# A change to a kernel

A Trainium2 kernel in raw Bass. Each change is traced through the code before it is run; then its result is given, and at the end why.

## The inputs

From the reference program:

~~~python
kernel_name = 'mk_recurrent_d1_jaxref_r4_60df3b'
~~~

The reference program's inputs, by name, type and shape:

~~~text
L0_attn_x: float32 [8, 512, 256]
L0_attn_w_q: float32 [256, 256]
L0_attn_w_k: float32 [256, 256]
L0_attn_w_v: float32 [256, 256]
L0_ffn_wqkv: float32 [2, 256, 1536]
L0_ffn_q_scale: float32 [2, 64]
L0_ffn_k_scale: float32 [2, 64]
L0_ffn_wo: float32 [2, 512, 256]
L0_ffn_ln_g: float32 [2, 256]
L0_ffn_ln_b: float32 [2, 256]
L0_ffn_w1: float32 [2, 256, 1364]
L0_ffn_b1: float32 [2, 1364]
L0_ffn_w2: float32 [2, 682, 256]
L0_ffn_b2: float32 [2, 256]
~~~

## The kernel

This version passes the check below. Parts that the changes do not touch are left out, as marked.

~~~python
from contextlib import ExitStack
import numpy as np
import concourse.bass as bass
from concourse import mybir
ALU = mybir.AluOpType
ACT = mybir.ActivationFunctionType
AX = mybir.AxisListType
F32 = mybir.dt.float32
F32R = mybir.dt.float32r
BF16 = mybir.dt.bfloat16
P = 128
B, N, D = 8, 512, 256
TT = N // P
KD = D // P
HEADS, DH = 8, 64
INNER = HEADS * DH
# ... lines 17 to 22 left out
LAYERS = 2
PAIRS = HEADS // 2
UNITS = 2 * PAIRS
QK_SCALE = 8.0
EPS = 1e-5
XW = 2 * (N + 4)
# ... lines 29 to 31 left out
def ge(engine, sem, value):
    if not isinstance(value, int) or value > 0:
        engine.wait_ge(sem, value)
def at(ap, i):
    return ap[:, bass.ds(i, 1)]
def x_view(xT, b):
    return xT[:, bass.ds(b, 1), 0:2 * X1].rearrange("p b (k c) -> p (b k) c", k=KD)[:, :, 0:N]
def h_view(xT, b):
# ... lines 40 to 45 stand in the diff
            return ctx.enter_context(nc.sbuf_tensor("w_" + name, shape, dt))
        self.io = io
        self.wq_hi = sb("wq_hi", [P, KD, 3 * INNER], F32R)
# ... lines 49 to 55 stand in the diff
        self.b1raw = sb("b1raw", [P, LAYERS, W1T])
        self.b1col = sb("b1", [P, LAYERS, W1T])
        self.b2col = sb("b2", [P, LAYERS, KD])
# ... lines 59 to 65 stand in the diff
            sp.dma_start(stage[:, k, :], self.io["wqkv"][layer, k * P:(k + 1) * P]).then_inc(self.S[f"wq_in{k}"], 16)
    def load_w1(self, sp, layer, stage):
        w1 = self.io["w1"][layer].rearrange("(k p) n -> p k n", p=P)
        sp.wait_ge(self.S["w1pad"], layer + 1)
        for s in range(2):
            sp.dma_start(stage[:, :, s * HFULL * P:(s + 1) * HFULL * P], w1[:, :, s * HID:s * HID + HFULL * P]).then_inc(self.S["w1_in"], 16)
# ... lines 72 to 78 stand in the diff
    def load_small(self, sp, scl, scls):
        io, small = self.io, self.S["small"]
        sp.dma_start(self.maskT[:, :], io["fmask"]).then_inc(small, 16)
        sp.wait_ge(self.S["b1pad"], 1)
        for l in range(LAYERS):
            sp.dma_start(self.cosT[:, l], io["fcos"]).then_inc(small, 16)
            sp.dma_start(self.sinT[:, l], io["fsin"]).then_inc(small, 16)
            for j, n in enumerate(("q_scale", "k_scale")):
                row = io[n][l:l + 1, :]
                sp.dma_start(scl[:, l, j, :], row.broadcast_to([P, DH])).then_inc(small, 16)
                for s in range(2):
                    sp.dma_start(scls[:, l, j, s * DH // 2:(s + 1) * DH // 2],
                                 row[:, (1 - s) * DH // 2:(2 - s) * DH // 2].broadcast_to([P, DH // 2])).then_inc(small, 16)
            for dst, n in ((self.gcol, "ln_g"), (self.bcol, "ln_b"), (self.b2col, "b2")):
                sp.dma_start(dst[:, l, :], io[n][l].rearrange("(k p) -> p k", p=P), allow_slow_non_contiguous=True).then_inc(small, 16)
            b1 = io["b1"][l]
            for s in range(2):
                full = b1[s * HID:s * HID + HFULL * P].rearrange("(j p) -> p j", p=P)
                sp.dma_start(self.b1raw[:, l, s * HFULL:(s + 1) * HFULL], full, allow_slow_non_contiguous=True).then_inc(small, 16)
                rest = b1[s * HID + HFULL * P:(s + 1) * HID].rearrange("(p j) -> p j", j=1)
                sp.dma_start(self.b1raw[s * GATE0:s * GATE0 + HREM, l, 2 * HFULL:W1T], rest, allow_slow_non_contiguous=True).then_inc(small, 16)
    SMALL = 16 * (1 + LAYERS * (2 + 2 * 3 + 3 + 4))
    def high_wqkv(self, act, layer, stage, k):
        act.wait_ge(self.S[f"wq_in{k}"], 16 * (layer + 1))
        act.activation(self.wq_hi[:, k, :], stage[:, k, :], ACT.Copy).then_inc(self.S["wq_hi"], 1)
    def high_w1(self, act, layer, stage, k):
        act.wait_ge(self.S["w1_in"], 64 * (layer + 1))
        act.wait_ge(self.S["small"], self.SMALL)
        act.activation(self.w1_hi[:, k, :], stage[:, k, :], ACT.Copy, scale=self.gcol[:, layer, k:k + 1]).then_inc(self.S["w1_hi"], 1)
    def low_wqkv(self, dve, layer, stage, k):
        dve.wait_ge(self.S["wq_hi"], KD * layer + k + 1)
        dve.tensor_tensor(self.wq_lo[:, k, :], stage[:, k, :], self.wq_hi[:, k, :].bitcast(F32), ALU.subtract).then_inc(self.S["wq_lo"], 1)
    def low_w1(self, dve, layer, stage, k):
# ... lines 112 to 117 stand in the diff
        for j in range(W1T):
            for k in range(KD):
                last = pe.matmul(ps[:, j:j + 1], stage[:, k, j * P:(j + 1) * P], self.bcol[:, layer, k:k + 1], start=(k == 0), stop=(k == KD - 1))
        last.then_inc(self.S["b1_ps"], 1)
    def b1_columns(self, dve, layer, ps):
        dve.wait_ge(self.S["b1_ps"], layer + 1)
        dve.tensor_tensor(self.b1col[:, layer, :], ps[:, 0:W1T], self.b1raw[:, layer, :], ALU.add).then_inc(self.S["b1_sb"], 1)
def attention_block(nc, outer, io, W, xT, ident, identb, ones, epsc):
    ctx = ExitStack()
    with ctx:
        def sb(name, shape, dt=F32):
            return ctx.enter_context(nc.sbuf_tensor(name, shape, dt))
        def pb(name):
            return ctx.enter_context(nc.psum_tensor(name, [P, 512], F32))
        def sem(name):
            return outer.enter_context(nc.semaphore("a_" + name))
        QKW = 2 * D
        stage_q = sb("aw_stage", [P, KD, 3 * INNER])
        wraw = stage_q[:, 0, :].rearrange("p (k n) -> p k n", k=3 * KD)
        whi = sb("aw_hi", [P, KD, 3 * D], F32R)
# ... lines 138 to 163 left out
        ring = [pb("a_ring0"), pb("a_ring1")]
# ... lines 165 to 173 left out
        S = {n: sem(n) for n in names}
# ... lines 175 to 188 left out
        WS = W.S
        @block.sync
        def _(sp):
            sp.dma_start(x_in[:, :, :], x_v[0]).then_inc(S["x_in0"], 16)
            for j, w in enumerate(("wq", "wk", "wv")):
                if j == 0:
                    sp.dma_start(ident[:, :], io["ident"]).then_inc(S["id_in"], 16)
                sp.dma_start(wraw[:, KD * j:KD * (j + 1), :], io[w].rearrange("(k p) d -> p k d", p=P)).then_inc(S["w_in"], 16)
            sp.dma_start(cosT[:, :, :], io["acos"]).then_inc(S["c_in"], 16)
            sp.dma_start(sinT[:, :, :], io["asin"]).then_inc(S["c_in"], 16)
            sp.dma_start(maskT[:, :], io["amask"]).then_inc(S["c_in"], 16)
            W.load_small(sp, scl, scls)
            W.load_wo(sp, 0)
            sp.wait_ge(WS["w2pad"], 1)
# ... lines 203 to 205 left out
            def step(i, front, back):
                if has_next(i, front):
                    ge(sp, S["xn"], i + 1)
                    sp.dma_start(at(x_in[:, :, :].unsqueeze(1), 0), x_v[bass.ds(i + 1, 1)].rearrange("b p t d -> p b t d")).then_inc(S["x_in0"], 16)
                if back:
                    ge(sp, S["o_sb"], TT * i)
                    sp.dma_start(s_v[bass.ds(i - 1, 1)].rearrange("b p t d -> p b t d"), O[:, :, :].unsqueeze(1)).then_inc(S["out_dma"], 16)
# ... lines 213 to 215 left out
            sp.wait_ge(S["out_dma"], 16 * (B + 1))
        @block.gpsimd
        def _(pool):
            pool.wait_ge(S["c_in"], 48)
            pool.wait_ge(WS["small"], W.SMALL)
            for l in range(LAYERS):
                for tab, s in ((W.cosT, scl), (W.sinT, scls)):
                    rows = tab[:, l].rearrange("p t j d -> p t (j d)")
                    pool.tensor_tensor(rows, rows, s[:, l].rearrange("p j d -> p (j d)").unsqueeze(1).broadcast_to([P, TT, 2 * DH]), ALU.mult).then_inc(WS["tabs"], 1)
            def step(i, front, back):
                if front:
                    for t in range(TT):
# ... lines 228 to 232 left out
                        pool.tensor_tensor(dst[:, :, :, 0], src[:, :, :, 1], tab[:, :, :, 0], ALU.mult).then_inc(S["t2_done"], 1)
                        pool.tensor_tensor(dst[:, :, :, 1], src[:, :, :, 0], tab[:, :, :, 1], ALU.mult).then_inc(S["t2_done"], 1)
            pipeline(pool, step)
        @block.scalar
        def _(act):
            act.preload_act_table_set(NLE)
            def proj(i, t):
                n = TILES * i + t
                ge(act, S["proj_ps"], n + 1)
                if t < TT:
                    ge(act, S["rot_done"], TT * i + t - 1)
                    act.activation(raw[:, t % 2, :], ring[t % 2][:, :], ACT.Copy).then_inc(S["proj_sb"], 1)
                else:
                    act.activation(V[:, t - TT, :], ring[t % 2][:, 0:D], ACT.Copy).then_inc(S["proj_sb"], 1)
# ... lines 247 to 251 left out
            def high(i):
                ge(act, S["xT_ps"], i + 1)
                for k in (1, 0):
                    act.activation(hhi[:, k, :], ring[k][:, :], ACT.Copy).then_inc(S["xT_hi"], 1)
            def copy_x(i):
                ge(act, S["xT_lo"], KD * i + 1)
                act.activation(xT[:, bass.ds(i, 1), X1:X1 + N], ring[1][:, :].unsqueeze(1), ACT.Copy).then_inc(S["xT_sb"], 1)
# ... lines 259 to 263 left out
            def out(i, t):
# ... lines 265 to 268 left out
                act.activation(O[:, t, :], psO[:, 0:D], ACT.Copy, scale=rinv[:, t:t + 1]).then_inc(S["o_sb"], 1)
            def qk_evac(i, t):
                ge(act, S["qkT_ps"], TT * i + t + 1)
                act.activation(QK[:, :, t * P:(t + 1) * P], qkT_bank[t % 2][:, :].rearrange("p (a c) -> p a c", c=P), ACT.Copy).then_inc(S["qkT_sb"], 1)
            def step(i, front, back):
# ... lines 274 to 291 left out
                if not front:
                    W.high_wqkv(act, 0, stage_q, 1)
# ... lines 294 to 304 left out
                    proj(i, 3)
                if back:
                    out(i, 3)
# ... lines 308 to 313 stand in the diff
                    proj(i, TT)
                    qk_evac(i, 2)
                    proj(i, TT + 1)
# ... lines 317 to 321 left out
            for j in range(3):
                act.wait_ge(S["w_tr"], j + 1)
                act.activation(whi[:, :, j * D:(j + 1) * D], w_bank[j][:, :].rearrange("p (k o) -> p k o", k=KD), ACT.Copy,
# ... lines 325 to 327 left out
        def _(dve):
            dve.memset(epsc[:, :], EPS).then_inc(S["consts"], 1)
            dve.memset(ones[:, :], 1.0 / D)
            dve.memset(xT[:, :, X1 - 1], 0.0)
            dve.memset(W.b1raw[:, :, :], 0.0).then_inc(WS["b1pad"], 1)
            dve.memset(W.w2[:, HFULL, :], 0.0).then_inc(WS["w2pad"], 1)
# ... lines 334 to 350 left out
            def low(i):
                ge(dve, S["xT_ps"], i + 1)
                for k in (1, 0):
                    ge(dve, S["xT_hi"], KD * i + KD - k)
                    dve.tensor_tensor(hlo[:, k, :], ring[k][:, :], hhi[:, k, :].bitcast(F32), ALU.subtract).then_inc(S["xT_lo"], 1)
                dve.tensor_copy(xT[:, bass.ds(i, 1), 0:N], ring[0][:, :].unsqueeze(1)).then_inc(S["xT_sb"], 1)
            def rotate(i, t):
                ge(dve, S["proj_sb"], TILES * i + t + 1)
                r = rot[:, t, :].rearrange("p (q d) -> p q d", q=2)
                tab = cosT[:, t, :].unsqueeze(1).broadcast_to([P, 2, D])
                dve.tensor_tensor(r, raw[:, t % 2, :].rearrange("p (q d) -> p q d", q=2), tab, ALU.mult).then_inc(S["t1_done"], 1)
                ge(dve, S["t1_done"], TT * i + t + 1)
                ge(dve, S["t2_done"], 2 * (TT * i + t + 1))
                dve.tensor_tensor(rot[:, t, :], rot[:, t, :], t2[:, t % 2, :], ALU.add).then_inc(S["rot_done"], 1)
            def maxima(i, t):
                n = TT * (i - 1) + t + 1
                ge(dve, S["s_ps"], n)
                dve.tensor_reduce(nb[:, t:t + 1], psS[t % 2][:, 0:(t + 1) * P], AX.X, ALU.max, negate=True).then_inc(S["m_bias"], 1)
# ... lines 369 to 375 left out
            def step(i, front, back):
# ... lines 377 to 380 left out
                else:
                    dve.wait_ge(S["rot_done"], TT * B)
                    dve.wait_ge(S["xn"], B)
                    dve.wait_ge(S["t2_done"], 2 * TT * B)
                    dve.memset(stage1[:, :, 2 * HFULL * P:], 0.0).then_inc(WS["w1pad"], 1)
# ... lines 386 to 395 left out
                if front:
                    rotate(i, 0)
# ... lines 398 to 404 left out
                if front:
                    rotate(i, 1)
                if back:
                    inverse(i, 3)
                    p_copy(i, 3)
                if not front:
                    for k in range(KD):
# ... lines 412 to 417 stand in the diff
                    rotate(i, 3)
            statistics(0)
            moments(0)
# ... lines 421 to 423 left out
            for j in range(3):
                dve.wait_ge(S["w_hi"], j + 1)
                part = slice(j * D, (j + 1) * D)
                dve.scalar_tensor_tensor(out=wlo[:, :, part], in0=w_bank[j][:, :].rearrange("p (k o) -> p k o", k=KD), scalar=w_scale[j],
                                         in1=whi[:, :, part].bitcast(F32), op0=ALU.mult, op1=ALU.subtract).then_inc(S["w_lo"], 1)
            pipeline(dve, step)
        @block.tensor
        def _(pe):
            pe.wait_ge(S["id_in"], 16)
            pe.wait_ge(S["w_in"], 48)
            for j in range(3):
                for k in range(KD):
                    for o in range(KD):
                        last = pe.transpose(w_bank[j][:, k * D + o * P:k * D + (o + 1) * P],
# ... lines 438 to 484 left out
            def values(i, t):
# ... lines 486 to 491 left out
                last.then_inc(S["o_ps"], 1)
            def step(i, front, back):
# ... lines 494 to 520 left out
                if not front:
                    W.b1_products(pe, 0, stage1, psT)
# ... lines 523 to 532 left out
def layers_block(nc, outer, io, W, xT, ident, identb, ones, epsc):
    ctx, stack = ExitStack(), ExitStack()
    with ctx, stack:
        def sb(name, shape, dt=F32):
            return ctx.enter_context(nc.sbuf_tensor("l_" + name, shape, dt))
        def pb(name, n=1):
            return ctx.enter_context(nc.psum_tensor("l_" + name, [P, 512 * n], F32))
# ... lines 540 to 548 stand in the diff
        probs = part(0, 0).rearrange("p (a c) -> p a c", a=2)
# ... lines 550 to 556 stand in the diff
        ssq = sb("ssq", [P, TT, 2, 2 * HEADS])
        lnq = sb("lnq", [P, TT, 2 * HEADS])
        rn = sb("rn", [P, TT, 2 * HEADS])
# ... lines 560 to 571 stand in the diff
        KT = part(0, 2).rearrange("p (b c) -> p b c", b=INNER // P)
        V = part(0, 3).rearrange("p (t c) -> p t c", t=TT)
        nb = sb("nb", [P, 3, TT])
        spare = sb("spare", [P, UNITS])
        sums = sb("sums", [P, 3, TT])
        rinv = sb("rinv", [P, 3, TT])
        ring = [pb("ring0"), pb("ring1")]
        psS = pb("psS", 2)
        psP = pb("psP", 2)
        psF = pb("psF", 2)
        scores_of = (psS, psF)
        down_of = (ring[1][:, :], psS[:, 0:N])
        proj_of = (ring[0][:, :], ring[1][:, :], psP[:, 0:N], psP[:, N:2 * N])
        hidden_of = ((psF[:, 0:N], psF[:, N:2 * N]), (ring[0][:, :], ring[1][:, :]))
# ... lines 586 to 592 stand in the diff
        xs = att[:, :, :].rearrange("p j (b t d) -> p j b t d", b=B, t=TT)
        xs_in = [sem(f"xs_in{b}") for b in range(B)]
        y_of = (psP[:, N:2 * N], psS[:, N:2 * N])
        block = stack.enter_context(nc.Block())
# ... lines 597 to 600 left out
        def pipeline(e, step):
            step(0, 0, None)
            with e.Fori(1, B - 1) as i:
                step(i, 0, 0)
            step(B - 1, 0, 0, True)
            step(B, 1, 0)
            with e.Fori(B + 1, 2 * B) as i:
                step(i, 1, 1)
            step(2 * B, None, 1)
        @block.sync
        def _(sp):
            sp.wait_ge(S["s_ps"], UNITS * B)
            W.load_wqkv(sp, 1, stage)
            sp.wait_ge(S["wo_ps"], B)
            W.load_wo(sp, 1)
            W.load_w1(sp, 1, stage1)
            sp.wait_ge(S["w2_ps"], KD * B)
            W.load_w2(sp, 1)
            sp.wait_ge(S["wo_ps"], LAYERS * B)
            for b in range(B):
                for j, n in enumerate(("x", "s")):
                    sp.dma_start(xs[:, j, b], io[n][b].rearrange("(t p) d -> p t d", p=P)).then_inc(xs_in[b], 16)
# ... lines 623 to 631 left out
            sp.wait_ge(S["out_done"], 16 * (B + 1))
        @block.gpsimd
        def _(pool):
            def add(i, t):
                n = TT * i + t + 1
                ge(pool, S["turned"], 2 * n)
                pool.tensor_tensor(rot[:, t, :], rot[:, t, :], t2[t % 2], ALU.add).then_inc(S["added"], 1)
            def scale(i, t):
# ... lines 640 to 643 left out
                pool.tensor_tensor(r, r, along(rn[:, t, :], DH), ALU.mult).then_inc(S["rot_done"], 1)
            def low(b, n):
                ge(pool, S["h_hi"], n)
                pool.tensor_tensor(hlo[:, :, :], h_view(xT, b), hhi[:, :, :].bitcast(F32), ALU.subtract).then_inc(S["h_lo"], 1)
            def step(i, la, lf, last=False):
                attn, ffn = la is not None, lf is not None
                def low_f():
                    ge(pool, S["f_hi"], i)
                    pool.tensor_tensor(flo[:, :, :], dF, fhi[:, :, :].bitcast(F32), ALU.subtract).then_inc(S["f_lo"], 1)
# ... lines 653 to 658 left out
                if attn:
# ... lines 660 to 665 left out
                    for u in range(UNITS):
                        ge(pool, S["rinv_done"], UNITS * i + u + 1)
                        inv = rinv[:, u % 3, :]
                        if u % 2:
                            pr = Pr[u % 3].rearrange("p (g c) -> p g c", g=4)
                            pool.tensor_tensor(pr, pr, along(inv, 2 * P), ALU.mult).then_inc(S["p_done"], 1)
                        else:
                            pr = Pr[u % 3].rearrange("p (h c) -> p h c", h=2)
                            inv = inv.rearrange("p (h t) -> p h t", h=2)
                            pool.tensor_tensor(pr[:, :, P:2 * P], pr[:, :, P:2 * P], inv[:, :, 0:1].broadcast_to([P, 2, P]), ALU.mult)
                            pool.tensor_tensor(pr[:, :, 2 * P:], pr[:, :, 2 * P:], inv[:, :, 1:2].broadcast_to([P, 2, 2 * P]), ALU.mult).then_inc(S["p_done"], 1)
# ... lines 677 to 679 left out
        def _(act):
            act.preload_act_table_set(NLE)
            def square_of(i, t, c):
                n = TT * i + t
                ge(act, S["proj_ps"], 3 * n + c + 1)
                ge(act, S["ssq_done"], n - 1)
                act.activation(sq[t % 2][:, c * INNER:(c + 1) * INNER], proj_of[(3 * t + c) % 4], ACT.Square).then_inc(S["sq_done"], 1)
            def inverse_norm(i, t):
                n = TT * i + t + 1
                ge(act, S["clamped"], n)
# ... lines 690 to 701 stand in the diff
            def high(b, n):
                ge(act, S["proj_ps"], 3 * TT * (n - 1))
                act.activation(hhi[:, :, :], h_view(xT, b), ACT.Copy).then_inc(S["h_hi"], 1)
            def q_evac(i, t):
                ge(act, S["qT_ps"], TT * i + t + 1)
                act.activation(QT[:, :, t * P:(t + 1) * P], psS[:, 0:512].rearrange("p (a c) -> p a c", c=P), ACT.Copy).then_inc(S["qT_sb"], 1)
            def gelu(i, j, l):
# ... lines 709 to 713 left out
                if j < HFULL:
                    act.activation(G[:, j % 2, :], gate, ACT.Gelu, bias=b1col[:, l, HFULL + j:HFULL + j + 1]).then_inc(S["gelu_done"], 1)
                else:
                    act.activation(G[0:HREM, j % 2, :], gate[GATE0:GATE0 + HREM, :], ACT.Gelu,
                                   bias=b1col[GATE0:GATE0 + HREM, l, 2 * HFULL:W1T]).then_inc(S["gelu_done"], 1)
            def p_evac(i, u):
                ge(act, S["pT_ps"], UNITS * i + u + 1)
                cols = columns_of(u)
                act.activation(PT[:, 0, cols], psP[:, 0:cols.stop - cols.start], ACT.Copy).then_inc(S["pT_sb0"], 1)
            def silu(n):
                b, c = n // KD, n % KD
                ge(act, S["y_ps"], n + 1)
# ... lines 726 to 732 stand in the diff
                for g in range(4):
                    c0 = P if u % 2 == 0 and g % 2 == 0 else 0
                    if g % 2 == 0:
                        ge(act, S["m_bias"], 2 * (UNITS * i + u) + g // 2 + 1)
# ... lines 737 to 739 left out
            def step(i, la, lf, last=False):
                attn, ffn = la is not None, lf is not None
                turn = attn and ffn and la != lf
                def square():
                    ge(act, S["d_done"], i)
                    act.activation(sqF[:, :, :], dF, ACT.Square).then_inc(S["sqF_done"], 1)
                def inverse_deviation():
                    ge(act, S["var_ps"], i)
                    act.activation(rstdF[:, :], psF[:, N:2 * N], ACT.Ln, bias=epsc[:, 0:1]).then_inc(S["lnF_done"], 1)
                    ge(act, S["lnF_done"], i)
                    act.activation(psF[:, 0:N], rstdF[:, :], ACT.Exp, scale=-0.5).then_inc(S["rstdF_done"], 1)
                def high_f():
                    ge(act, S["hn_done"], i)
                    act.activation(fhi[:, :, :], dF, ACT.Copy).then_inc(S["f_hi"], 1)
                if not attn:
# ... lines 755 to 757 left out
                    square()
# ... lines 759 to 764 left out
                    act.preload_act_table_set(SILU)
                    for n in range(10, 2 * B):
                        silu(n)
# ... lines 768 to 774 stand in the diff
                    evacuate(i, 2)
                if ffn:
                    high_f()
                if attn:
                    evacuate(i, 3)
                    inverse_norm(i, 3)
                for j in range(HT):
                    if ffn:
                        gelu(i, j, lf)
                    if attn and j < TT:
# ... lines 785 to 790 stand in the diff
                        if 3 <= u < UNITS + 3:
                            p_evac(i, u - 3)
                        if u < UNITS:
# ... lines 794 to 796 left out
                        if turn and UNITS <= u < UNITS + KD:
                            W.high_w1(act, 1, stage1, u - UNITS)
                        if last and u == UNITS + 3:
                            for k in range(KD):
                                W.high_wqkv(act, 1, stage, k)
# ... lines 802 to 804 left out
        def _(dve):
            dve.memset(U[:, HFULL, :], 0.0)
            dve.memset(ssq[:, :, 1, :], 1e-24)
            def rotate(i, t, l, between=None):
                n = TT * i + t
                for j in range(2):
                    ge(dve, S["sq_done"], 2 * n + j + 1)
                    if j == 0:
                        ge(dve, S["added"], n - 1)
                    bank, own = proj_of[(3 * t + j) % 4], slice(j * INNER, (j + 1) * INNER)
                    dve.tensor_tensor(heads_of(rot[:, t, own], HEADS), heads_of(bank, HEADS),
                                      cosT[:, l, t, j, :].unsqueeze(1).broadcast_to([P, HEADS, DH]), ALU.mult)
                    src = bank.rearrange("p (h s d) -> p h s d", h=HEADS, s=2)
                    dst = t2[t % 2][:, own].rearrange("p (h s d) -> p h s d", h=HEADS, s=2)
                    tab = sinT[:, l, t, j, :].rearrange("p (s d) -> p s d", s=2)
# ... lines 820 to 828 stand in the diff
                u = i - 1
                ge(dve, S["gelu_done"], HT * u + j + 1)
                gate, value = hidden_of[j % 2]
                if j < HFULL:
                    dve.scalar_tensor_tensor(out=U[:, j, :], in0=value, scalar=b1col[:, l, j:j + 1], in1=G[:, j % 2, :],
                                             op0=ALU.add, op1=ALU.mult).then_inc(S["u_done"], 1)
                else:
                    dve.scalar_tensor_tensor(out=U[0:HREM, j, :], in0=gate[0:HREM, :], scalar=b1col[0:HREM, l, 2 * HFULL:W1T],
                                             in1=G[0:HREM, j % 2, :], op0=ALU.add, op1=ALU.mult).then_inc(S["u_done"], 1)
            def add_ffn(i, c, l):
                ge(dve, S["w2_ps"], KD * (i - 1) + c + 1)
                xk = xT[:, bass.ds(i - 1 - B * l, 1), c * X1:c * X1 + N]
                dve.scalar_tensor_tensor(out=xk, in0=down_of[c].unsqueeze(1), scalar=b2col[:, l, c:c + 1], in1=xk,
                                         op0=ALU.add, op1=ALU.add).then_inc(S["x_ffn"], 1)
            def combine(b, few=slice(0, KD)):
# ... lines 844 to 846 left out
                g = xT[:, b, 0:2 * X1].rearrange("p (k c) -> p k c", k=KD)[:, few, 0:N].rearrange("p k (t d) -> p k t d", t=TT)
                x, s = (xs[:, j, b].rearrange("p t (k d) -> p k t d", k=KD)[:, few] for j in range(2))
                dve.tensor_tensor(g, g, s, ALU.mult).then_inc(S["prod_done"], 1)
                ge(dve, S["prod_done"], n)
                dve.tensor_tensor(x, g, x, ALU.add).then_inc(S["sum_done"], 1)
            def least_of(i, u):
# ... lines 853 to 855 left out
                for g in range(4):
                    c0 = P if u % 2 == 0 and g % 2 == 0 else 0
                    block = ps[:, g * 2 * P + c0:(g + 1) * 2 * P]
                    last = dve.tensor_tensor_reduce(out=block, in0=block, in1=maskT[:, c0:2 * P], scale=1.0, scalar=3e38, op0=ALU.add, op1=ALU.min,
# ... lines 860 to 863 left out
                ge(dve, S["exp_done"], UNITS * i + u + 1)
                dve.reciprocal(rinv[:, u % 3, :], sums[:, u % 3, :]).then_inc(S["rinv_done"], 1)
            def p_evac(i, u):
# ... lines 867 to 872 stand in the diff
            def step(i, la, lf, last=False):
# ... lines 874 to 883 stand in the diff
                    for k in range(KD):
                        last = dve.tensor_tensor(dF[:, k], dF[:, k], psF[:, 0:N], ALU.mult)
                    last.then_inc(S["hn_done"], 1)
                if not attn:
# ... lines 888 to 893 stand in the diff
                    combine(2)
                    combine(3)
                    gated(i, 0, lf)
# ... lines 897 to 901 left out
                    combine(6)
                    combine(7, slice(0, 1))
                    add_ffn(i, 1, lf)
# ... lines 905 to 913 stand in the diff
                    normalize()
                if attn:
                    rotate(i, 2, la)
                    rotate(i, 3, la)
                for j in range(HT):
                    if ffn:
                        gated(i, j, lf)
                    if attn and j < TT:
                        k_evac(i, j)
# ... lines 923 to 928 stand in the diff
                            least_of(i, u)
                        if 1 <= u <= UNITS:
                            inverse_sum(i, u - 1)
                        if u == 4 and ffn:
# ... lines 933 to 942 stand in the diff
                if attn:
                    ge(dve, S["wo_ps"], i + 1)
                    for k in range(KD):
                        xk = xT[:, bass.ds(i - B * la, 1), k * X1:k * X1 + N]
                        dve.tensor_tensor(xk, xk, psF[:, k * N:(k + 1) * N].unsqueeze(1), ALU.add).then_inc(S["x_attn"], 1)
# ... lines 948 to 954 stand in the diff
            def project(i, t):
                for c in range(3):
                    m, of = 0, 3 * t + c - 4
# ... lines 958 to 963 left out
                    for k in range(KD):
                        for a, w in ((hhi, wq_hi), (hhi, wq_lo), (hlo, wq_hi)):
                            last = pe.matmul(proj_of[(3 * t + c) % 4], a[:, k, t * P:(t + 1) * P], w[:, k, c * INNER:(c + 1) * INNER],
                                             start=(m == 0), stop=(m == 3 * KD - 1))
# ... lines 968 to 982 stand in the diff
                if j == 1 and attn:
                    ge(pe, S["turned"], 2 * TT * (i + 1))
                    ge(pe, S["v_sb"], TT * (i + 1))
# ... lines 986 to 988 left out
                for tile, bank in tiles:
                    m = 0
                    for k in range(KD):
                        for w, a in ((w1_hi, fhi), (w1_lo, fhi), (w1_hi, flo)):
# ... lines 993 to 995 left out
            def down(i, c, tiles):
                for k in tiles:
                    if c == 0 and k >= HFULL - 1:
                        ge(pe, S["u_done"], HT * (i - 1) + k + 1)
                    last = pe.matmul(down_of[c], w2[:, k, c * P:(c + 1) * P], U[:, k, :], start=(k == 0), stop=(k == HT - 1))
# ... lines 1001 to 1012 left out
            def scores(i, u):
                pair, half = u // 2, u % 2
# ... lines 1015 to 1020 left out
                for tt in range(2):
                    t = half * 2 + tt
                    c0 = 0 if t else P
                    for par in range(2):
                        rows = slice(par * DH, (par + 1) * DH)
                        last = pe.matmul(ps[:, par * 512 + tt * 2 * P + c0:par * 512 + (tt + 1) * 2 * P], QT[rows, pair, t * P:(t + 1) * P],
                                         KT[rows, pair, max(t - 1, 0) * P:(t + 1) * P], start=True, stop=True, skip_group_check=True)
                last.then_inc(S["s_ps"], 1)
            def p_transposes(i, u):
                ge(pe, S["p_done"], UNITS * i + u + 1)
                if u:
                    ge(pe, S["pT_sb0"], UNITS * i + u)
                    ge(pe, S["pT_sb1"], UNITS * i + u)
# ... lines 1034 to 1040 left out
            def values(i, pair, ffn):
                if pair == 1 and ffn:
                    ge(pe, S["x_ffn"], KD * (i - 1) + 1)
                ge(pe, S["pT_sb0"], UNITS * i + 2 * pair + 2)
                ge(pe, S["pT_sb1"], UNITS * i + 2 * pair + 2)
# ... lines 1046 to 1052 stand in the diff
                        rows, h = slice(par * DH, (par + 1) * DH), 2 * pair + par
                        last = pe.matmul(ring[pair % 2][rows, t * P:t * P + w], V[:, t, h * DH:(h + 1) * DH], PT[:, par, t * 2 * P:t * 2 * P + w],
                                         start=(t == 0), stop=(t == TT - 1), skip_group_check=True)
                last.then_inc(S["o_ps"], 1)
            def turned_back(n):
                b, c = n // KD, n % KD
                ge(pe, S["x_ffn"], KD * (B + b) + (c + 1 if b == B - 1 else KD))
                ge(pe, S["silu_done"], n - 1)
                for t in range(TT):
                    last = pe.transpose(y_of[n % 2][:, t * P:(t + 1) * P], xT[:, b, c * X1 + t * P:c * X1 + (t + 1) * P], ident[:, :])
# ... lines 1063 to 1072 stand in the diff
                attn, ffn = la is not None, lf is not None
                turn = attn and ffn and la != lf
                if not attn:
# ... lines 1076 to 1082 left out
                    for j in range(HT):
                        hidden(i, j, attn)
                    ge(pe, S["x_attn"], KD * i)
# ... lines 1086 to 1093 left out
                if turn:
                    pe.wait_ge(WS["wq_lo"], KD * LAYERS)
# ... lines 1096 to 1116 left out
                if ffn:
                    ge(pe, S["x_attn"], KD * i)
                    down(i, 0, range(0, 3))
                if attn:
                    for u in range(2, UNITS + 3):
                        if u < UNITS:
                            scores(i, u)
                        if ffn and 2 <= u <= 4:
                            down(i, 0, range(u + 1, u + 2))
                        if u >= 5 and u % 2:
                            values(i, (u - 5) // 2, ffn)
                        if u >= 3:
                            p_transposes(i, u - 3)
                        if ffn and u == UNITS - 1:
                            ge(pe, S["exp_done"], UNITS * i + UNITS - 1)
                            down(i, 1, range(0, 1))
                        if ffn and u == UNITS:
                            down(i, 1, range(1, 4))
                        if ffn and u == UNITS + 1:
                            down(i, 1, range(4, HT))
# ... lines 1137 to 1143 stand in the diff
                    if turn:
                        pe.wait_ge(WS["w1_lo"], KD * LAYERS)
# ... lines 1146 to 1152 stand in the diff
def build(nc, io):
    with ExitStack() as ctx:
        xT = ctx.enter_context(nc.sbuf_tensor("xT", [P, B, XW], F32))
        ident = ctx.enter_context(nc.sbuf_tensor("ident", [P, P], F32))
        identb = ctx.enter_context(nc.sbuf_tensor("identb", [P, P], BF16))
        ones = ctx.enter_context(nc.sbuf_tensor("ones", [P, P], F32))
        epsc = ctx.enter_context(nc.sbuf_tensor("eps", [P, 1], F32))
        W = Weights(ctx, nc, io)
        attention_block(nc, ctx, io, W, xT, ident, identb, ones, epsc)
        layers_block(nc, ctx, io, W, xT, ident, identb, ones, epsc)
def shape_constants():
    f = np.float32
    i = np.arange(D // 2, dtype=f)
    theta = np.power(f(10000.0), f(-2.0) * (i - f(1.0)) / f(D)).astype(f)
# ... lines 1167 to 1170 left out
    asin = np.stack((s, -s), axis=-1).reshape(N, D)
# ... lines 1172 to 1192 left out
NAMES = dict(x="L0_attn_x", wq="L0_attn_w_q", wk="L0_attn_w_k", wv="L0_attn_w_v", wqkv="L0_ffn_wqkv", q_scale="L0_ffn_q_scale",
             k_scale="L0_ffn_k_scale", wo="L0_ffn_wo", ln_g="L0_ffn_ln_g", ln_b="L0_ffn_ln_b", w1="L0_ffn_w1", b1="L0_ffn_b1",
             w2="L0_ffn_w2", b2="L0_ffn_b2")
def kernel(**inputs):
# ... lines 1197 to 1200 left out
    arrays, io = {}, {}
# ... lines 1202 to 1205 left out
    for key, a in arrays.items():
        io[key[3:]] = nc.dram_tensor(key, a.shape, mybir.dt.from_np(a.dtype), kind="ExternalInput").ap()
    io["s"] = nc.dram_tensor("scratch_s", (B, N, D), F32, kind="Internal").ap()
    io["out"] = nc.dram_tensor("out_dram", (B, N, D), F32, kind="ExternalOutput").ap()
# ... lines 1210 to 1212 left out
~~~

## The check

Each version is built for the chip and then run in the instruction-level simulator with its race detector on. The run must end, and the outputs must be finite and agree with the reference within bounds. A version can fail by a data race, a semaphore race, a deadlock, NaN or inf, wrong values, a read of memory that it has not written, or a refusal by the build. The simulator fills memory that was never written with NaN and refuses most reads of bytes that still belong to an earlier tile.

## Change 1, to the kernel above

~~~diff
--- before.py
+++ after.py
@@ -40,6 +40,8 @@
     return xT[:, bass.ds(b, 1), 0:2 * (X1 - 1)].rearrange("p b (k c) -> p (b k) c", k=KD)[:, :, 0:N]
 def along(ap, n):
     return ap.unsqueeze(2).broadcast_to([ap.shape[0], ap.shape[1], n])
+def up32(n):
+    return (n + 31) // 32 * 32
 class Weights:
     def __init__(self, ctx, nc, io):
         def sb(name, shape, dt=F32):
@@ -49,7 +51,10 @@
         self.wq_lo = sb("wq_lo", [P, KD, 3 * INNER], F32R)
         self.w1_hi = sb("w1_hi", [P, KD, W1T * P], F32R)
         self.w1_lo = sb("w1_lo", [P, KD, W1T * P], F32R)
-        self.wo = sb("wo", [P, INNER // P, D])
+        self.wo_hi = sb("wo_hi", [P, INNER // P, D], F32R)
+        place = up32(nc.sbuf_base)
+        self.wo_lo = sb("wo_lo", [P, INNER // P, D], F32R)
+        self.wo_raw = nc.alloc_sbuf_tensor_at("w_wo_raw", [P, INNER // P, D], F32, offset=place)
         self.w2 = sb("w2", [P, HT, D])
         self.gcol = sb("g", [P, LAYERS, KD])
         self.bcol = sb("b", [P, LAYERS, KD])
@@ -59,7 +64,7 @@
         self.cosT = sb("cos", [P, LAYERS, TT, 2, DH])
         self.sinT = sb("sin", [P, LAYERS, TT, 2, DH])
         self.maskT = sb("mask", [P, 2 * P], BF16)
-        names = ("wq_in0 wq_in1 w1_in small tabs w1pad w2pad wo_in w2_in b1pad wq_hi wq_lo w1_hi w1_lo b1_ps b1_sb").split()
+        names = ("wq_in0 wq_in1 w1_in small tabs w1pad w2pad wo_in wo_hi wo_lo w2_in b1pad wq_hi wq_lo w1_hi w1_lo b1_ps b1_sb").split()
         self.S = {n: ctx.enter_context(nc.semaphore("w_" + n)) for n in names}
     def load_wqkv(self, sp, layer, stage):
         for k in range(KD):
@@ -72,7 +77,7 @@
             c = 2 * HFULL * P + s * GATE0
             sp.dma_start(stage[:, :, c:c + HREM], w1[:, :, s * HID + HFULL * P:(s + 1) * HID]).then_inc(self.S["w1_in"], 16)
     def load_wo(self, sp, layer):
-        sp.dma_start(self.wo[:, :, :], self.io["wo"][layer].rearrange("(k p) n -> p k n", p=P)).then_inc(self.S["wo_in"], 16)
+        sp.dma_start(self.wo_raw[:, :, :], self.io["wo"][layer].rearrange("(k p) n -> p k n", p=P)).then_inc(self.S["wo_in"], 16)
     def load_w2(self, sp, layer):
         sp.dma_start(self.w2[:, 0:HFULL, :], self.io["w2"][layer, 0:HFULL * P].rearrange("(k p) n -> p k n", p=P)).then_inc(self.S["w2_in"], 16)
         sp.dma_start(self.w2[0:HREM, HFULL, :], self.io["w2"][layer, HFULL * P:HID]).then_inc(self.S["w2_in"], 16)
@@ -112,6 +117,12 @@
         dve.wait_ge(self.S["w1_hi"], KD * layer + k + 1)
         dve.scalar_tensor_tensor(out=self.w1_lo[:, k, :], in0=stage[:, k, :], scalar=self.gcol[:, layer, k:k + 1],
                                  in1=self.w1_hi[:, k, :].bitcast(F32), op0=ALU.mult, op1=ALU.subtract).then_inc(self.S["w1_lo"], 1)
+    def high_wo(self, act, layer):
+        act.wait_ge(self.S["wo_in"], 16 * (layer + 1))
+        act.activation(self.wo_hi[:, :, :], self.wo_raw[:, :, :], ACT.Copy).then_inc(self.S["wo_hi"], 1)
+    def low_wo(self, dve, layer):
+        dve.wait_ge(self.S["wo_hi"], layer + 1)
+        dve.tensor_tensor(self.wo_lo[:, :, :], self.wo_raw[:, :, :], self.wo_hi[:, :, :].bitcast(F32), ALU.subtract).then_inc(self.S["wo_lo"], 1)
     def b1_products(self, pe, layer, stage, ps):
         pe.wait_ge(self.S["w1_in"], 64 * (layer + 1))
         pe.wait_ge(self.S["small"], self.SMALL)
@@ -308,6 +319,7 @@
                 if not front:
                     for k in range(KD):
                         W.high_w1(act, 0, stage1, k)
+                    W.high_wo(act, 0)
                 if front:
                     qk_evac(i, 0)
                     qk_evac(i, 1)
@@ -412,6 +424,7 @@
                         W.low_wqkv(dve, 0, stage_q, k)
                     for k in range(KD):
                         W.low_w1(dve, 0, stage1, k)
+                    W.low_wo(dve, 0)
                     W.b1_columns(dve, 0, psT)
                 if front:
                     rotate(i, 2)
@@ -540,9 +553,10 @@
         def sem(name):
             return outer.enter_context(nc.semaphore("l_" + name))
         QKW = 2 * INNER
-        wq_hi, wq_lo, w1_hi, w1_lo, wo, w2 = W.wq_hi, W.wq_lo, W.w1_hi, W.w1_lo, W.wo, W.w2
+        wq_hi, wq_lo, w1_hi, w1_lo, w2 = W.wq_hi, W.wq_lo, W.w1_hi, W.w1_lo, W.w2
         b1col, b2col = W.b1col, W.b2col
         cosT, sinT, maskT = W.cosT, W.sinT, W.maskT
+        att_place = up32(nc.sbuf_base)
         att = sb("att", [P, 2, B * TT * D])
         def part(half, quarter, quarters=1):
             return att[:, half, quarter * 2 * QKW:(quarter + quarters) * 2 * QKW]
@@ -550,7 +564,8 @@
         tmp = part(0, 1).rearrange("p (a c) -> p a c", a=2)
         more = part(1, 3).rearrange("p (a c) -> p a c", a=2)
         sq, t2 = (more[:, 1, :], tmp[:, 0, :]), (tmp[:, 1, :], more[:, 0, :])
-        OT = tmp[:, :, :].rearrange("p a (b c) -> p (a b) c", c=N)
+        OT_hi = nc.alloc_sbuf_tensor_at("l_ot_hi", [P, PAIRS, N], F32R, offset=att_place + 8 * QKW)
+        OT_lo = nc.alloc_sbuf_tensor_at("l_ot_lo", [P, PAIRS, N], F32R, offset=att_place + 7 * 8 * QKW)
         rot = part(1, 0, 2).rearrange("p (a c) -> p a c", a=TT)
         PT = rot[:, 0:2, :]
         Pr = (probs[:, 0, :], probs[:, 1, :], rot[:, 2, :])
@@ -560,12 +575,13 @@
         hhi = sb("hhi", [P, KD, N], F32R)
         hlo = sb("hlo", [P, KD, N], F32R)
         ffn_buf = sb("ffn", [P, 6 + HT, N])
+        place = up32(nc.sbuf_base)
+        fhi = sb("fhi", [P, KD, N], F32R)
+        fhi_raw = nc.alloc_sbuf_tensor_at("l_fhi_raw", [P, KD, N], F32, offset=place)
         FW = ffn_buf[:, 0:6, :]
         stage1 = FW[:, :, :].rearrange("p a b -> p (a b)")[:, 0:KD * W1T * P].rearrange("p (k n) -> p k n", k=KD)
-        dF, sqF, G = FW[:, 0:2, :], FW[:, 2:4, :], FW[:, 4:6, :]
-        fhi = sb("fhi", [P, KD, N], F32R)
+        dF, sqF, G, rstdF = FW[:, 0:2, :], fhi_raw[:, :, :], FW[:, 4:6, :], FW[:, 2, :]
         flo = sb("flo", [P, KD, N], F32R)
-        rstdF = sb("rstdF", [P, N])
         U = ffn_buf[:, 6:6 + HT, :]
         QT = part(1, 2).rearrange("p (b c) -> p b c", b=INNER // P)
         stage = part(1, 2, 2)[:, 0:KD * 3 * INNER].rearrange("p (k n) -> p k n", k=KD)
@@ -586,7 +602,7 @@
         names = ("h_ready "
                  "h_hi h_lo proj_ps v_sb sq_done ssq_done turned added rot_done clamped lnq_done rn_done "
                  "qT_ps qT_sb kT_ps kT_sb s_ps m_bias exp_done rinv_done p_done pT_ps "
-                 "pT_sb0 pT_sb1 o_ps o_sb wo_ps x_attn mean_ps d_done sqF_done var_ps lnF_done rstdF_done hn_done "
+                 "pT_sb0 pT_sb1 o_ps o_hi o_lo wo_ps x_attn h_sum mean_ps d_done sqF_done sq_sum var_ps lnF_done rstdF_done hn_done "
                  "f_hi f_lo w1_ps gelu_done u_done w2_ps x_ffn y_ps silu_done prod_done sum_done out_done").split()
         S = {n: sem(n) for n in names}
         WS = W.S
@@ -690,12 +706,10 @@
                 act.activation(lnq[:, t, :], lnq[:, t, :], ACT.Ln).then_inc(S["lnq_done"], 1)
                 ge(act, S["lnq_done"], n)
                 act.activation(rn[:, t, :], lnq[:, t, :], ACT.Exp, scale=-0.5).then_inc(S["rn_done"], 1)
-            def evacuate(i, t, between=None):
+            def evacuate(i, t):
                 square_of(i, t, 0)
                 if t:
                     inverse_norm(i, t - 1)
-                if between:
-                    between()
                 square_of(i, t, 1)
                 ge(act, S["proj_ps"], 3 * (TT * i + t) + 3)
                 act.activation(V[:, t, :], proj_of[(3 * t + 2) % 4], ACT.Copy).then_inc(S["v_sb"], 1)
@@ -726,7 +740,7 @@
                 act.activation(xT[:, b, c * X1:c * X1 + N], y_of[n % 2], ACT.Silu).then_inc(S["silu_done"], 1)
             def o_evac(i, pair):
                 ge(act, S["o_ps"], PAIRS * i + pair + 1)
-                act.activation(OT[:, pair, :], ring[pair % 2][:, :], ACT.Copy).then_inc(S["o_sb"], 1)
+                act.activation(OT_hi[:, pair, :], ring[pair % 2][:, :], ACT.Copy).then_inc(S["o_hi"], 1)
             def softmax(i, u):
                 ge(act, S["pT_ps"], UNITS * i + u - 2)
                 ps = scores_of[u % 2]
@@ -768,7 +782,9 @@
                     return
                 if attn:
                     evacuate(i, 0)
-                    evacuate(i, 1, square if ffn else None)
+                    if ffn:
+                        square()
+                    evacuate(i, 1)
                 if attn and ffn:
                     inverse_deviation()
                 if attn:
@@ -785,6 +801,8 @@
                         q_evac(i, j)
                     if attn and j == 1:
                         high((i + 1) % B, i + 2)
+                    if turn and j == TT:
+                        W.high_wo(act, 1)
                 if attn:
                     act.preload_act_table_set(NLE)
                     for u in range(UNITS + 5):
@@ -820,9 +838,9 @@
                     for s in range(2):
                         last = dve.tensor_tensor(dst[:, :, s, :], src[:, :, 1 - s, :], tab[:, s, :].unsqueeze(1).broadcast_to([P, HEADS, DH // 2]), ALU.mult)
                     last.then_inc(S["turned"], 1)
-                dve.tensor_reduce(ssq[:, t, 0, :], sq[t % 2].rearrange("p (h d) -> p h d", d=DH), AX.X, ALU.add).then_inc(S["ssq_done"], 1)
                 if between:
                     between()
+                dve.tensor_reduce(ssq[:, t, 0, :], sq[t % 2].rearrange("p (h d) -> p h d", d=DH), AX.X, ALU.add).then_inc(S["ssq_done"], 1)
                 ge(dve, S["ssq_done"], n + 1)
                 dve.tensor_reduce(lnq[:, t, :], ssq[:, t].rearrange("p a c -> p c a"), AX.X, ALU.max).then_inc(S["clamped"], 1)
             def gated(i, j, l):
@@ -867,6 +885,9 @@
                 ge(dve, S["pT_ps"], UNITS * i + u + 1)
                 cols = columns_of(u)
                 dve.tensor_copy(PT[:, 1, cols], psP[:, 512:512 + cols.stop - cols.start]).then_inc(S["pT_sb1"], 1)
+            def o_low(i, pair):
+                ge(dve, S["o_hi"], PAIRS * i + pair + 1)
+                dve.tensor_tensor(OT_lo[:, pair, :], ring[pair % 2][:, :], OT_hi[:, pair, :].bitcast(F32), ALU.subtract).then_inc(S["o_lo"], 1)
             def k_evac(i, t):
                 ge(dve, S["kT_ps"], TT * i + t + 1)
                 dve.tensor_copy(KT[:, :, t * P:(t + 1) * P], psS[:, 512:1024].rearrange("p (a c) -> p a c", c=P)).then_inc(S["kT_sb"], 1)
@@ -874,10 +895,14 @@
                 attn, ffn = la is not None, lf is not None
                 turn = attn and ffn and la != lf
                 def less_mean():
+                    ge(dve, S["h_ready"], i)
                     ge(dve, S["mean_ps"], i)
                     for k in range(KD):
                         last = dve.tensor_tensor(dF[:, k], dF[:, k], psF[:, 0:N], ALU.subtract)
                     last.then_inc(S["d_done"], 1)
+                def sum_squares():
+                    ge(dve, S["sqF_done"], i)
+                    dve.tensor_tensor(sqF[:, 0, :], sqF[:, 0, :], sqF[:, 1, :], ALU.add).then_inc(S["sq_sum"], 1)
                 def normalize():
                     ge(dve, S["rstdF_done"], i)
                     ge(dve, S["d_done"], i)
@@ -888,6 +913,7 @@
                     less_mean()
                     combine(0)
                     combine(1)
+                    sum_squares()
                     normalize()
                     ge(dve, S["f_hi"], i)
                     dve.tensor_tensor(flo[:, :, :], dF, fhi[:, :, :].bitcast(F32), ALU.subtract).then_inc(S["f_lo"], 1)
@@ -905,9 +931,9 @@
                     combine(7, slice(1, 2))
                     return
                 if attn:
-                    rotate(i, 0, la)
+                    rotate(i, 0, la, less_mean if ffn else None)
                 if attn and ffn:
-                    less_mean()
+                    sum_squares()
                 if attn:
                     rotate(i, 1, la)
                 if attn and ffn:
@@ -923,6 +949,7 @@
                 if turn:
                     ge(dve, S["u_done"], HT * i)
                     dve.memset(stage1[:, :, 2 * HFULL * P:], 0.0).then_inc(WS["w1pad"], 1)
+                    W.low_wo(dve, 1)
                 if attn:
                     for u in range(UNITS + 3):
                         if u < UNITS:
@@ -933,10 +960,14 @@
                             add_ffn(i, 0, lf)
                         if u >= 3:
                             p_evac(i, u - 3)
+                        if u >= 6 and u % 2 == 0:
+                            o_low(i, u // 2 - 3)
                         if turn and UNITS <= u < UNITS + KD:
                             W.low_w1(dve, 1, stage1, u - UNITS)
                 if ffn:
                     add_ffn(i, 1, lf)
+                if attn:
+                    o_low(i, PAIRS - 1)
                 if last:
                     for k in range(KD):
                         W.low_wqkv(dve, 1, stage, k)
@@ -948,7 +979,9 @@
                     if turn:
                         W.b1_columns(dve, 1, psS[:, N:2 * N])
                     ge(dve, S["x_attn"], KD * (i + 1))
-                    dve.tensor_scalar(dF, h_view(xT, i - B * la), 1.0, None, ALU.mult).then_inc(S["h_ready"], 1)
+                    h = h_view(xT, i - B * la)
+                    dve.tensor_tensor(rstdF[:, :].unsqueeze(1), h[:, 0:1, :], h[:, 1:2, :], ALU.add).then_inc(S["h_sum"], 1)
+                    dve.tensor_scalar(dF, h, 1.0, None, ALU.mult).then_inc(S["h_ready"], 1)
             pipeline(dve, step)
         @block.tensor
         def _(pe):
@@ -968,15 +1001,11 @@
                             m += 1
                     last.then_inc(S["proj_ps"], 1)
             def mean(i):
-                ge(pe, S["h_ready"], i)
-                for k in range(KD):
-                    last = pe.matmul(psF[:, 0:N], ones[:, :], dF[:, k], start=(k == 0), stop=(k == KD - 1))
-                last.then_inc(S["mean_ps"], 1)
+                ge(pe, S["h_sum"], i)
+                pe.matmul(psF[:, 0:N], ones[:, :], rstdF[:, :], start=True, stop=True).then_inc(S["mean_ps"], 1)
             def variance(i):
-                ge(pe, S["sqF_done"], i)
-                for k in range(KD):
-                    last = pe.matmul(psF[:, N:2 * N], ones[:, :], sqF[:, k, :], start=(k == 0), stop=(k == KD - 1))
-                last.then_inc(S["var_ps"], 1)
+                ge(pe, S["sq_sum"], i)
+                pe.matmul(psF[:, N:2 * N], ones[:, :], sqF[:, 0, :], start=True, stop=True).then_inc(S["var_ps"], 1)
             def hidden(i, j, attn):
                 u = i - 1
                 ge(pe, S["f_lo"], i)
@@ -1046,7 +1075,7 @@
                 if pair == 0:
                     ge(pe, S["v_sb"], TT * (i + 1))
                 if pair >= 2:
-                    ge(pe, S["o_sb"], PAIRS * i + pair - 1)
+                    ge(pe, S["o_lo"], PAIRS * i + pair - 1)
                 for t in range(TT):
                     w = 2 * P if t < TT - 1 else P
                     for par in range(2):
@@ -1063,10 +1092,11 @@
                 last.then_inc(S["y_ps"], 1)
             def output(i, pairs):
                 for a in pairs:
-                    ge(pe, S["o_sb"], PAIRS * i + a + 1)
+                    ge(pe, S["o_lo"], PAIRS * i + a + 1)
                     for c in range(KD):
-                        last = pe.matmul(psF[:, c * N:(c + 1) * N], wo[:, a, c * P:(c + 1) * P], OT[:, a, :],
-                                         start=(a == 0), stop=(a == PAIRS - 1))
+                        for m, (w, o) in enumerate(((W.wo_hi, OT_hi), (W.wo_hi, OT_lo), (W.wo_lo, OT_hi))):
+                            last = pe.matmul(psF[:, c * N:(c + 1) * N], w[:, a, c * P:(c + 1) * P], o[:, a, :],
+                                             start=(a == 0 and m == 0), stop=(a == PAIRS - 1 and m == 2))
                 if PAIRS - 1 in pairs:
                     last.then_inc(S["wo_ps"], 1)
             def step(i, la, lf, last=False):
@@ -1137,7 +1167,7 @@
                         if turn and u == UNITS + 1:
                             W.b1_products(pe, 1, stage1, psS[:, N:2 * N])
                     if turn:
-                        pe.wait_ge(WS["wo_in"], 16 * LAYERS)
+                        pe.wait_ge(WS["wo_lo"], LAYERS)
                     output(i, range(0, 1))
                     values(i, PAIRS - 1, ffn)
                     output(i, range(1, PAIRS))
@@ -1146,7 +1176,7 @@
                         pe.wait_ge(WS["w2_in"], 32 * LAYERS)
             pe.wait_ge(WS["wq_lo"], KD)
             pe.wait_ge(WS["w1_lo"], KD)
-            pe.wait_ge(WS["wo_in"], 16)
+            pe.wait_ge(WS["wo_lo"], 1)
             pe.wait_ge(WS["w2_in"], 32)
             pipeline(pe, step)
         stack.close()
~~~

### Trace

1. Hunks, in order.
- `up32` is added.
- `Weights`: `wo` becomes `wo_hi` and `wo_lo` (F32R). `wo_raw` (F32) is placed at the base that `wo_lo` takes. New semaphores `wo_hi`, `wo_lo`.
- `load_wo` fills `wo_raw`; `high_wo` (ScalarE) and `low_wo` (VectorE) are added, with calls for layer 0.
- Layers: `att_place`. `OT` (in `tmp`) becomes `OT_hi` at `att_place + 8*QKW` and `OT_lo` at `att_place + 7*8*QKW`.
- `sqF` moves onto the bytes of `fhi`; `rstdF` moves to `FW[:, 2, :]`.
- `o_sb` is replaced by `o_hi`, `o_lo`; `h_sum`, `sq_sum` are new.
- `evacuate` loses `between`, and `square()` is called between the two evacuations.
- `o_evac` writes `OT_hi`; `high_wo(act, 1)` runs at the turn.
- `rotate` runs `between` before the `ssq` reduce; `o_low`, `sum_squares`, `low_wo(dve, 1)` and the h sum are added.
- TensorE: `mean` and `variance` are one matmul each, `values` waits on `o_lo`, `output` does three products, and two waits move from `wo_in` to `wo_lo`.

2. `wo_raw` over `wo_lo`. Could the in-place subtraction or the reload damage live weights? `low_wo` reads `wo_raw` and writes `wo_lo` at the same address, element for element. The 4-byte types match, and `out` equals `in0` exactly. ScalarE's read is earlier: `dve.wait_ge(self.S["wo_hi"], layer + 1)`. For layer 1 the queue waits `wo_ps >= B` before `load_wo`, so every layer-0 `output` has completed. `high_wo(act, 1)` waits `wo_in >= 32`, and its overwrite of `wo_hi` inherits that order. The first layer-1 `output` waits `WS["wo_lo"], LAYERS`. This closes.

3. Could the reload deadlock? `load_wo` is issued before `load_w1`, so it does not need the second `w1pad`. `wo_ps = B` comes at the end of step B-1, and `high_wo` waits in step B at `j == TT`. VectorE reaches `low_wo(dve, 1)` after its `gated` loop. No cycle is visible in the printed lines.

4. `sqF` over `fhi`. Could `square()` of step i overwrite `fhi` under `hidden` of step i-1? ScalarE waits `d_done >= i`; VectorE incremented it after `mean_ps >= i`. `mean(i)` follows the earlier `hidden` matmuls on TensorE, and the Trainium skill states that matmuls start and complete in program order. The `flo` subtraction was covered by `ge(pe, S["f_lo"], i)` before those matmuls. In the other direction, `high_f` writes after `hn_done >= i`, which follows `rstdF_done`, `var_ps` and `sq_sum`. The variance matmul and the VectorE read of `sqF[:, 1, :]` are therefore over. All of `fhi` is rewritten before use as F32R. Closed.

5. `rstdF` in `FW[:, 2, :]`. Its cycle in step i is: h sum (previous step), `mean` read, ScalarE `Ln` write, `Exp` read, next h sum. `h_sum` is i at the start of step i, and `mean(i)` waits i. `Ln` waits `var_ps >= i`, which descends from `mean_ps`. The next h sum follows `normalize`, which waits `rstdF_done >= i`.
At the turn, `stage1` spans floats 0 to KD*W1T*P and may include slot 2. The padding memset comes after that `rstdF_done` wait. The h sum at the end of step B comes after `low_w1` (hence `w1_hi`) and after `b1_columns`, which waits for `b1_ps`. Closed.

6. `sum_squares` and `less_mean`. The former waits `sqF_done >= i`, writes half 0 in place and increments `sq_sum`. The latter now waits `h_ready >= i`, met by VectorE's own earlier write. The position of `mean(i)` among the projections is left out, so the start of step i cannot be traced fully.

7. The ring under `o_low`. ScalarE reads `ring[pair % 2]`, increments `o_hi`, then VectorE waits `PAIRS * i + pair + 1` and reads the same bank. There is no simultaneous bank access. `values(i, 2)` waits `o_lo >= 4i + 1`, from `o_low(i, 0)` at VectorE u = 6. `values(i, 3)` waits `4i + 2`, from u = 8. `o_low(i, 1)` at u = 8 needs `values(i, 1)` at TensorE u = 7, which needs `pT_sb1 >= 8i + 4`, from `p_evac(3)` at u = 6. The chain advances.

8. Where does `OT_lo` lie? QKW = 2 * 512 = 1024. A quarter is 2 * QKW = 2048 floats = 8192 bytes = 8 * QKW bytes. A half of `att` is B*TT*D = 8192 floats, four quarters. Offset 8*QKW is half 0, quarter 1, the old `OT` place. Offset 56*QKW is the seventh quarter, half 1, quarter 3: `more`. `OT_lo` holds PAIRS * N = 2048 floats, the whole quarter. Pairs 0 and 1 take floats 0 to 1023 of it, `more[:, 0, :]`, which is `t2[1]`. Pairs 2 and 3 take `sq[0]`.

9. Who else uses that quarter? `stage = part(1, 2, 2)[:, 0:KD * 3 * INNER]` has 2 * 3 * 512 = 3072 floats from the start of quarter 2. Floats 2048 to 3071 are the first 1024 of quarter 3. Those are exactly `OT_lo[:, 0:2, :]`. Row k = 1 of `stage` is floats 1536 to 3071, so the second transfer of `load_wqkv` writes them. The old `OT` in `tmp` had no overlap with `stage`.

10. What orders the two? The queue has `sp.wait_ge(S["s_ps"], UNITS * B)` = 64 and then `W.load_wqkv(sp, 1, stage)`, whose printed body has no wait. `s_ps` reaches 64 when `scores(7, 7)` completes, in step 7 at TensorE u = 7. After that point:
- TensorE in the same u = 7 runs `values(7, 1)`; only then can `o_low(7, 1)` write `OT_lo[:, 1, :]`, at VectorE u = 8.
- `output(7, range(0, 1))` reads `OT_lo[:, 0, :]` after the whole u loop, and `output(7, range(1, PAIRS))` reads pair 1 later still.
No wait of the DMA covers `o_lo` or `wo_ps`; the `wo_ps >= B` wait stands after `load_wqkv`. In the reverse direction, `output` waits only `o_lo`. Does `high_wqkv` help? It waits `wq_in1` and runs on ScalarE at u = 11, without ordering `o_low(7, 1)` after the transfer. Thus the DMA write is unordered with a VectorE write and with TensorE reads, on every schedule.

11. Remaining places. Could the next step's `sq[0]` write meet `output(i)` reads? `square_of` waits `proj_ps` of the new step; the printed `output` precedes it on TensorE, apart from left-out lines. In `output`, the accumulation starts only at a = 0, m = 0 and stops at a = 3, m = 2, with F32R on both sides of each product. Growth is 4 KiB for `wo_lo` less 2 KiB for `rstdF`, and the total cannot be formed.

12. Weighing. The aliases of steps 2, 4 and 5 are ordered. The placement in step 9 puts pairs 0 and 1 of `OT_lo` in the bytes that the layer-1 QKV load takes while they are live. The consequence could also be wrong values, but the unordered pair exists regardless of timing, and the race detector meets it at the end of layer 0. The forecast is a data race.

Verdict before the run: it fails with a data race (chance of passing: 4 in 100).

### Result

The version failed with a data race.

~~~text
RaceCondition: Single-core race (core 0)
WRITE(l_ot_lo_1319) without proper synchronization with prior op WRITE(l_att) that updates w_wq_in1 to 32, but this WRITE only waited on w_wq_in1 >= 16. The prior op is SDMA packets on HWDGE queue of SP (qSPDynamicHW) engines 0,1,2,3,4,5,6,7,8,9,10,11,12,13,14,15 (#64 on engine 0).
Prior Instruction I-1326 :  SP DMACopy out=[dt.float32@l_att_set+13824:[[16384, 128], [1, 1536]]] in=[dt.float32@in_wqkv_set+589824:[[1536, 128], [1, 1536]]] queue=qSPDynamicHW mode=Copy oob_is_err=True cce_op=AluOpType.bypass single_packet=False ant_dge_precooked=True  update:S[w_wq_in1]+=16
Current Instruction I-3446 : DVE TensorTensor wait:S[l_o_hi]>=29 out=[dt.float32r@l_ot_lo_1319_set:[[2048, 128], [1, 512]]] in=[dt.float32@l_ring0_set:[[512, 128], [1, 512]], dt.float32@l_ot_hi_1318_set:[[2048, 128], [1, 512]]] op=AluOpType.subtract  update:S[l_o_lo]++1
~~~

## Trying a fix

Step 10 of the trace found this fault. The prior write is row k = 1 of `stage` (`l_att` floats 13824 to 15359, `w_wq_in1` to 32). The current write, `l_o_hi` >= 29 = 4 * 7 + 1, is `o_low(7, 0)`. Pairs 0 and 1 need bytes outside `stage`; delaying the load risks a wait cycle through `high_wqkv`.

~~~diff
--- before.py
+++ after.py
@@ -566,5 +566,6 @@
         sq, t2 = (more[:, 1, :], tmp[:, 0, :]), (tmp[:, 1, :], more[:, 0, :])
         OT_hi = nc.alloc_sbuf_tensor_at("l_ot_hi", [P, PAIRS, N], F32R, offset=att_place + 8 * QKW)
-        OT_lo = nc.alloc_sbuf_tensor_at("l_ot_lo", [P, PAIRS, N], F32R, offset=att_place + 7 * 8 * QKW)
+        OT_lo = [nc.alloc_sbuf_tensor_at(f"l_ot_lo{a}", [P, 1, N], F32R, offset=att_place + (11 + 4 * (a // 2)) * 4 * QKW + (a % 2) * 4 * N)
+                 for a in range(PAIRS)]
         rot = part(1, 0, 2).rearrange("p (a c) -> p a c", a=TT)
         PT = rot[:, 0:2, :]
@@ -888,5 +889,5 @@
             def o_low(i, pair):
                 ge(dve, S["o_hi"], PAIRS * i + pair + 1)
-                dve.tensor_tensor(OT_lo[:, pair, :], ring[pair % 2][:, :], OT_hi[:, pair, :].bitcast(F32), ALU.subtract).then_inc(S["o_lo"], 1)
+                dve.tensor_tensor(OT_lo[pair][:, 0, :], ring[pair % 2][:, :], OT_hi[:, pair, :].bitcast(F32), ALU.subtract).then_inc(S["o_lo"], 1)
             def k_evac(i, t):
                 ge(dve, S["kT_ps"], TT * i + t + 1)
@@ -1095,6 +1096,7 @@
                     ge(pe, S["o_lo"], PAIRS * i + a + 1)
                     for c in range(KD):
-                        for m, (w, o) in enumerate(((W.wo_hi, OT_hi), (W.wo_hi, OT_lo), (W.wo_lo, OT_hi))):
-                            last = pe.matmul(psF[:, c * N:(c + 1) * N], w[:, a, c * P:(c + 1) * P], o[:, a, :],
+                        hi, lo = OT_hi[:, a, :], OT_lo[a][:, 0, :]
+                        for m, (w, o) in enumerate(((W.wo_hi, hi), (W.wo_hi, lo), (W.wo_lo, hi))):
+                            last = pe.matmul(psF[:, c * N:(c + 1) * N], w[:, a, c * P:(c + 1) * P], o,
                                              start=(a == 0 and m == 0), stop=(a == PAIRS - 1 and m == 2))
                 if PAIRS - 1 in pairs:
~~~

In pieces of QKW floats, `stage` fills 12 to 14. Pairs 0 and 1 now lie in piece 11, `rot[:, 3, :]`, and pairs 2 and 3 stay in 15. The transposes likely end their reads of piece 11 before `values`, and the next `rotate` to write it follows VectorE's `wo_ps` wait. The space total is unchanged. The main risk is a second fault in the turn at step B or in layer 1, which the first run never reached. A pass is likely. Chance of passing: 82 in 100.

The patched version passed the check.

The run confirms that `OT_lo` in pieces 11 and 15 passes, turn and layer 1 included; the patched version was not run on a chip. It cures the fault: the load and `OT_lo` share no byte, no wait is added, and all three products of `output` stay. It gives up only the single contiguous `OT_lo`. That the transposes end before `values`, and that a later load risks a wait cycle, were guesses at left-out lines.

## Why change 1 failed

The rule comes from the message and the Trainium skill's page on DMA: a DMA is ordered against an engine's later access by a wait on its completion semaphore, and here no wait covers this DMA. Before the change `OT` lay in `tmp`, half 0, quarter 1, so the early load could not meet it.

A chip could be harmed: a DMA that lands between the subtraction and the read by `output` replaces `OT_lo` by weights, and a subtraction after the DMA corrupts the staged weights (not run).

The trace in hindsight. The forecast was right. Steps 8 to 10 decided it, and they hold: the byte place of `OT_lo`, the shared floats and the missing wait. Step 10 names the write of `o_low(7, 1)` and the reads by `output`; the message reports `o_low(7, 0)` first, a further access to the shared bytes that step 10 does not list. Step 6 left the start of step i open because the place of `mean(i)` is not printed, and step 11 could form no space total. The patched version keeps both as they are, so in the simulator neither one fails.

To carry over. When a buffer is moved by a fixed offset into a shared arena, compute its range and compare it with every other view of the arena, including staging areas that an early-released DMA fills. Where they share bytes, check that waits order the DMA against every read and write of the moved buffer, and not only against those of the old tenants.
